# A change to a kernel

A Trainium2 kernel in Tile for eight cores. Each change is traced through the code before it is run; then its result is given, and at the end why.

## The inputs

From the reference program:

~~~python
kernel_name = 'mk_xattn_seq_d2_seqx_r4_41b850'
~~~

The reference program's inputs, by name, type and shape, before any split over the cores:

~~~text
x: bfloat16 [8, 512, 256]
ctx_1024: bfloat16 [8, 1024, 256]
L0_xattn_W_qkv: bfloat16 [768, 256]
L0_xattn_b_qkv: bfloat16 [768]
L0_xattn_W_o: bfloat16 [256, 256]
L0_xattn_b_o: bfloat16 [256]
L0_xattn_ln_gamma: bfloat16 [256]
L0_xattn_ln_beta: bfloat16 [256]
L1_xattn_Wq: bfloat16 [256, 256]
L1_xattn_bq: bfloat16 [256]
L1_xattn_Wk: bfloat16 [256, 256]
L1_xattn_bk: bfloat16 [256]
L1_xattn_Wv: bfloat16 [256, 256]
L1_xattn_bv: bfloat16 [256]
L1_xattn_Wo: bfloat16 [256, 256]
L1_xattn_bo: bfloat16 [256]
L1_xattn_ln_gamma: bfloat16 [256]
L1_xattn_ln_beta: bfloat16 [256]
~~~

## The kernel

This version passes the check below.

~~~python
import concourse.bass as bass
from concourse import mybir
BF = mybir.dt.bfloat16
F32 = mybir.dt.float32
I32 = mybir.dt.int32
ALU = mybir.AluOpType
ACTF = mybir.ActivationFunctionType
AX = mybir.AxisListType
ET = mybir.EngineType
ALL8 = ("core_a", "core_b", "hbm")
GROUPS = [list(range(8))]
def input_shard_spec():
    return {"x": (ALL8, None, None), "ctx_1024": (ALL8, None, None)}
def kernel(tc, ins, outs):
    from contextlib import ExitStack
    import struct
    nc = tc.nc
    P = 128
    NQT, NKT, QB = 4, 8, 256
    two_ones = struct.unpack("<f", struct.pack("<I", 0x3F803F80))[0]
    V, A, G, T, S = nc.vector, nc.scalar, nc.gpsimd, nc.tensor, nc.sync
    with ExitStack() as es:
        const = es.enter_context(tc.tile_pool(name="const", bufs=1))
        work = es.enter_context(tc.tile_pool(name="work", bufs=2))
        pp = es.enter_context(tc.tile_pool(name="pp", bufs=7))
        es.enter_context(tc.manual_schedule(engines={ET.PE, ET.Activation, ET.DVE, ET.SP}))
        ct = lambda shape, dt, name: const.tile(shape, dt, name=name)
        wt = lambda shape, dt, name: work.tile(shape, dt, name=name, tag=name)
        wqkv = [ct([P, 2, 256], BF, f"wqkv{i}") for i in range(3)]
        wsrc = ins["L0_xattn_W_qkv"][:, :].rearrange("(t p) c -> p t c", p=P)
        ctx = [ct([P, 4, 256], BF, f"ctx{i}") for i in range(2)]
        csrc = ins["ctx_1024"][0, :, :].rearrange("(p t) c -> p t c", p=P)
        xs = [ct([P, 2, 256], BF, f"xs{i}") for i in range(2)]
        xsrc = ins["x"][0, :, :].rearrange("(p t) c -> p t c", p=P)
        bqkv = ins["L0_xattn_b_qkv"]
        csplit = lambda ap: ap.rearrange("(c p) -> c p", p=P)
        brow0 = ct([6, P], BF, "brow0")
        S.dma_start(out=ctx[0][:], in_=csrc[:, 0:4, :])
        A.dma_start(out=wqkv[1][:], in_=wsrc[:, 2:4, :])
        S.dma_start(out=xs[0][:], in_=xsrc[:, 0:2, :])
        A.dma_start(out=wqkv[0][:], in_=wsrc[:, 0:2, :])
        S.dma_start(out=brow0[:], in_=csplit(bqkv[:]))
        A.dma_start(out=ctx[1][:], in_=csrc[:, 4:8, :])
        S.dma_start(out=wqkv[2][:], in_=wsrc[:, 4:6, :])
        A.preload_act_table_set("natural_log_exp_and_others")
        S.dma_start(out=xs[1][:], in_=xsrc[:, 2:4, :])
        u32 = lambda ap: ap.bitcast(F32)
        ident = ct([P, P], BF, "ident")
        G.memset(u32(ident[:]), two_ones)
        G.affine_select(out=ident[:], in_=ident[:], compare_op=ALU.is_equal, fill=0.0, base=0,
                        pattern=[[-1, P]], channel_multiplier=1)
        wqT = [ct([P, 2, 2, 2, 4, 2, 16], BF, f"wqT{l}") for l in range(2)]
        V.memset(u32(wqT[0][:].rearrange("p c a e j f d -> p (c a e j f d)")), 0.0)
        vaug = [[ct([P, 2, 16, 32], BF, f"vaug{l}_{k}") for k in range(NKT // 2)] for l in range(2)]
        for k in range(NKT // 2):
            G.memset(u32(vaug[0][k][:].rearrange("p k h e -> p (k h) e"))[:, :, 8:16], two_ones)
        brow1 = ct([10, P], BF, "brow1")
        for k, n in enumerate(("bq", "bk", "ln_gamma", "ln_beta", "bv")):
            G.dma_start(out=brow1[2 * k:2 * k + 2, :], in_=csplit(ins["L1_xattn_" + n][:]))
        wo = [ct([P, 2, 256], BF, f"wo{l}") for l in range(2)]
        S.dma_start(out=wo[0][:], in_=ins["L0_xattn_W_o"][:, :].rearrange("(t p) c -> p t c", p=P))
        w1 = {"Wo": wo[1]}
        for n in ("Wk", "Wv", "Wq"):
            w1[n] = ct([P, 2, 256], BF, "w1" + n)
        for n in ("Wk", "Wv", "Wq", "Wo"):
            S.dma_start(out=w1[n][:], in_=ins["L1_xattn_" + n][:, :].rearrange("(t p) c -> p t c", p=P))
        bc = {}
        for n, key in (("bo0", "L0_xattn_b_o"), ("g0", "L0_xattn_ln_gamma"), ("b0", "L0_xattn_ln_beta"), ("bo1", "L1_xattn_bo")):
            bc[n] = ct([P, 256], BF, "bc_" + n)
            S.dma_start(out=bc[n][:], in_=ins[key][:].partition_broadcast(P))
        ones = ct([P, P], F32, "ones")
        G.memset(ones[:], 1.0)
        G.memset(u32(wqT[1][:].rearrange("p c a e j f d -> p (c a e j f d)")), 0.0)
        wop = [ct([P, 2, 4, 4, 32], BF, f"wop{l}") for l in range(2)]
        for l in range(2):
            G.memset(u32(wop[l][:].rearrange("p o g j e -> p (o g j e)")), 0.0)
        for k in range(NKT // 2):
            G.memset(u32(vaug[1][k][:].rearrange("p k h e -> p (k h) e"))[:, :, 8:16], two_ones)
        bT0 = ct([P, 6], F32, "bT0")
        bT1 = ct([P, 10], F32, "bT1")
        qb = [ct([P, 2, 2], F32, f"qb{l}") for l in range(2)]
        emask = ct([P, 2], F32, "emask")
        def bias_cols(l, alloc=None):
            src, n, dst = ((brow0, 6, bT0), (brow1, 10, bT1))[l]
            ps = (alloc or mtile)(n, BF)
            T.transpose(ps[:], src[:], ident[0:n, 0:n])
            V.tensor_copy(dst[:], ps[:])
            V.tensor_tensor(qb[l][:], dst[:, 0:2].unsqueeze(2).to_broadcast([P, 2, 2]),
                            emask[:].unsqueeze(1).to_broadcast([P, 2, 2]), ALU.mult)
        def copy(out, in_, eng):
            A.copy(out, in_) if eng is A else eng.tensor_copy(out, in_)
        ctxT = [ct([P, 2, 512], BF, f"ctxT{i}") for i in range(2)]
        xT = [ct([P, 2, QB], BF, f"xT{i}") for i in range(2)]
        kT = [[ct([P, 1024], BF, f"kT{l}_{a}") for a in range(2)] for l in range(2)]
        qT = [[[ct([P, 2, QB], BF, f"qT{l}_{b}_{a}") for a in range(2)] for b in range(2)] for l in range(2)]
        turn, main = [0], {}
        def on(bank, n, dt):
            return (bank if dt == F32 else bank.bitcast(dt))[:, 0:n]
        def mtile(n, dt):
            turn[0] ^= 1
            return on(main["misc"][turn[0]][:], n, dt)
        def bank(ap):
            return lambda n, dt: on(ap, n, dt)
        def t_ctx(i, c, eng, alloc=mtile):
            ps = alloc(512, BF)
            for k in range(4):
                T.transpose(ps[:, k * P:(k + 1) * P], ctx[i][:, k, c * P:(c + 1) * P], ident[:])
            copy(ctxT[i][:, c, :], ps[:], eng)
        def t_x(i, eng, alloc=mtile):
            ps = alloc(512, BF)
            for c in range(2):
                for k in range(2):
                    T.transpose(ps[:, (2 * c + k) * P:(2 * c + k + 1) * P], xs[i][:, k, c * P:(c + 1) * P], ident[:])
            copy(xT[i][:].rearrange("p c q -> p (c q)"), ps[:], eng)
        def t_w(src, dst, eng, alloc=mtile):
            ps = alloc(512, BF)
            for c in range(2):
                for o in range(2):
                    T.transpose(ps[:, (2 * c + o) * P:(2 * c + o + 1) * P], src[:, o, c * P:(c + 1) * P], ident[:])
            copy(dst[:].rearrange("p c o -> p (c o)"), ps[:], eng)
        def t_wq(src, dst, engs, halves=(0, 1), alloc=mtile):
            n = len(halves)
            ps = alloc(256 * n, BF)
            for c in range(2):
                for k, o in enumerate(halves):
                    T.transpose(ps[:, (n * c + k) * P:(n * c + k + 1) * P], src[:, o, c * P:(c + 1) * P], ident[:])
            v = ps[:].rearrange("p (c n j e d) -> p c n j e d", c=2, n=n, j=4, e=2)
            for e in range(2):
                for k, o in enumerate(halves):
                    copy(dst[:, :, o, e, :, e, :], v[:, :, k, :, e, :], engs[e])
        def t_wh(src, dst, o, eng, alloc=mtile):
            ps = alloc(256, BF)
            for c in range(2):
                T.transpose(ps[:, c * P:(c + 1) * P], src[:, o, c * P:(c + 1) * P], ident[:])
            copy(dst[:, :, o * P:(o + 1) * P], ps[:].rearrange("p (c o) -> p c o", c=2), eng)
        def evac(out, ps, scale, b, eng):
            if eng is A:
                A.activation(out, ps, ACTF.Identity, bias=b, scale=(1.0 if scale is None else scale))
            elif scale is None:
                V.tensor_scalar(out, ps, b, None, ALU.add)
            else:
                V.tensor_scalar(out, ps, scale, b, ALU.mult, ALU.add)
        def proj_k(l, a, lo, n, w, scale, eng, alloc=mtile):
            ps = alloc(n, F32)
            h, r = lo // 512, lo % 512
            for c in range(2):
                T.matmul(ps[:], w[:, c, a * P:(a + 1) * P], ctxT[h][:, c, r:r + n], start=(c == 0), stop=(c == 1))
            evac(kT[l][a][:, lo:lo + n], ps[:], scale, (bT0, bT1)[l][:, 2 + a:3 + a], eng)
        def q_mm(l, a, e, srcT, ps):
            for c in range(2):
                T.matmul(ps, wqT[l][:, c, a, e].rearrange("p j f d -> p (j f d)"), srcT[:, c, :], start=(c == 0), stop=(c == 1))
        def proj_q1(l, b, a, e, srcT, scale, eng, alloc=mtile):
            ps = alloc(QB, F32)
            q_mm(l, a, e, srcT, ps[:])
            evac(qT[l][b][a][:, e, :], ps[:], scale, qb[l][:, a, e:e + 1], eng)
        def proj_q(l, b, a, srcT, scale, alloc=mtile):
            ps = alloc(2 * QB, F32)
            for e in range(2):
                q_mm(l, a, e, srcT, ps[:, e * QB:(e + 1) * QB])
            v = ps[:].rearrange("p (e q) -> p e q", e=2)
            bias = qb[l][:, a, :].unsqueeze(2).to_broadcast([P, 2, QB])
            if scale is None:
                V.tensor_tensor(qT[l][b][a][:], v, bias, ALU.add)
            else:
                V.scalar_tensor_tensor(qT[l][b][a][:], v, scale, bias, ALU.mult, ALU.add)
        def proj_v(l, kp, w, scale, eng, alloc=mtile):
            ps = alloc(512, F32)
            for kk in range(2):
                kt = 2 * kp + kk
                for c in range(2):
                    T.matmul(ps[:, kk * 256:(kk + 1) * 256], ctxT[kt // 4][:, c, (kt % 4) * P:(kt % 4 + 1) * P], w[:, c, :], start=(c == 0), stop=(c == 1))
            o = vaug[l][kp][:, :, :, 0:16]
            v = ps[:].rearrange("p (k h d) -> p k h d", k=2, d=16)
            if scale is None:
                copy(o, v, eng)
            else:
                V.tensor_scalar(o, v, scale, None, ALU.mult)
        plain = [(g, kp) for g in range(4) for kp in range(4)]
        first = [(g, kp) for h in range(2) for g in range(2) for kp in (2 * h, 2 * h + 1)] + plain[8:]
        short = [(g, kp) for g in range(4) for kp in range(2)]
        blocks = {(0, 0): (0, 256, first), (0, 1): (256, 256, plain), (1, 0): (0, 256, plain), (1, 1): (256, 128, short), (1, 2): (384, 128, short)}
        units = [(l, b, g, kp, j) for (l, b), (_, _, order) in blocks.items() for g, kp in order for j in range(4)]
        pvord = list(range(0, 8)) + list(range(16, 24)) + list(range(8, 16)) + list(range(24, len(units)))
        steps, p0 = [], 0
        while p0 < len(units):
            n = min(2 if len(steps) % 2 else 3, len(units) - p0)
            steps.append(list(range(p0, p0 + n)))
            p0 += n
        onT, where = {}, {}
        def scores(s):
            st = main["st2"] if s % 2 else main["st3"]
            for kk in range(4):
                for i, u in enumerate(steps[s]):
                    l, b, g, kp, j = units[u]
                    q0, nq, _ = blocks[(l, b)]
                    if kk * nq < 512:
                        kt = kp * (512 // nq) + kk
                        T.matmul(st[:, i, kk * nq:(kk + 1) * nq], kT[l][g // 2][32 * j:32 * j + 32, kt * P:(kt + 1) * P],
                                 qT[l][q0 // QB][g // 2][32 * j:32 * j + 32, g % 2, q0 % QB:q0 % QB + nq], start=True, stop=True)
        def expo(s):
            n = len(steps[s])
            st = main["st2"] if s % 2 else main["st3"]
            pt = pp.tile([P, n, 512], BF, name=f"pt{s % 2}", tag=f"pt{s % 2}")
            A.activation(pt[:], st[:, 0:n], ACTF.Exp, scale=0.25)
            for i, u in enumerate(steps[s]):
                where[u] = (pt, i)
        def norm(l, b, g):
            n = blocks[(l, b)][1]
            a = main["acc"][:, 0:n]
            t1 = wt([P, n // 32, 32], F32, f"t1_{n}")
            V.transpose(t1[:].rearrange("p b e -> p (b e)"), a)
            rec = wt([P, n // 32, 1], F32, f"rec_{n}")
            V.reciprocal(rec[:], t1[:, :, 16:17])
            t2 = wt([P, n // 32, 32], BF, f"t2_{n}")
            V.tensor_tensor(t2[:], t1[:], rec[:].to_broadcast([P, n // 32, 32]), ALU.mult)
            V.transpose(onT[(l, b)][:, g, :], t2[:].rearrange("p b e -> p (b e)"))
        def pv(us):
            l, b, g = units[us[0]][:3]
            n = blocks[(l, b)][1]
            if (l, b) not in onT:
                onT[(l, b)] = ct([P, 4, n], BF, f"onT{l}_{b}")
            w = 512 // n
            for kk in range(w):
                for u in us:
                    kp, j = units[u][3:]
                    pt, i = where[u]
                    h = (g // 2) * 8 + 2 * j + g % 2
                    kt = kp * w + kk
                    T.matmul(main["acc"][32 * j:32 * j + 32, 0:n], vaug[l][kt // 2][:, kt % 2, h, :], pt[:, i, kk * n:(kk + 1) * n],
                             start=(kt == 0), stop=(kt == NKT - 1))
            if (kp + 1) * w == NKT and j == 3:
                norm(l, b, g)
        def out_proj(o, w, t, alloc=mtile):
            ps = alloc(256, F32)
            for g in range(4):
                T.matmul(ps[:], o[:, g, t * P:(t + 1) * P], w[:, g, :], start=(g == 0), stop=(g == 3))
            return ps
        woT = [ct([P, 4, 256], BF, f"woT{l}") for l in range(2)]
        woTp = [ct([P, 2, 256], BF, f"woTp{l}") for l in range(2)]
        bof = [ct([P, 256], F32, f"bof{l}") for l in range(2)]
        def wo_pad(l, src):
            for o in range(2):
                for a in range(2):
                    G.tensor_copy(wop[l][:, o, 2 * a:2 * a + 2, :, 0:16].rearrange("p e j d -> p j e d"),
                                  src[:, o, a * P:(a + 1) * P].rearrange("p (j e d) -> p j e d", e=2, d=16))
        def t_wo(l, eng):
            ps = mtile(1024, BF)
            for g in range(4):
                for o in range(2):
                    T.transpose(ps[:, (2 * g + o) * P:(2 * g + o + 1) * P], wop[l][:, o, g].rearrange("p j e -> p (j e)"), ident[:])
            copy(woT[l][:].rearrange("p g o -> p (g o)"), ps[:], eng)
        bvl = [ct([P, 2, P], BF, f"bvl{l}") for l in range(2)]
        def bv_lhs(l):
            for c in range(2):
                V.tensor_copy(bvl[l][:, c, :], (bT0[:, 4 + c:5 + c], bT1[:, 8 + c:9 + c])[l].to_broadcast([P, P]))
        def bo_fold(l, scale, bcast):
            ps = mtile(256, F32)
            for c in range(2):
                T.matmul(ps[:], bvl[l][:, c, :], woTp[l][:, c, :], start=(c == 0), stop=(c == 1))
            if scale is None:
                V.tensor_tensor(bof[l][:], ps[:], bcast[:], ALU.add)
            else:
                V.scalar_tensor_tensor(bof[l][:], ps[:], scale, bcast[:], ALU.mult, ALU.add)
        xb0 = [ct([P, 2, 256], F32, f"xb0_{b}") for b in range(2)]
        xb1 = [ct([P, 2, 256], F32, f"xb1_{b}") for b in range(2)]
        gam, tern = {}, {}
        QN = ("Wk", "Wv", "Wq", "Wo")
        part, gm = ct([P, 4], F32, "part"), ct([P, 4], F32, "gm")
        thr = ct([P, 2, 4], F32, "thr")
        def quant_sum(i):
            V.tensor_reduce(part[:, i:i + 1], w1[QN[i]][:].rearrange("p t c -> p (t c)"), AX.X, ALU.add, apply_absolute_value=True)
        def quant_thr():
            ps = mtile(4, F32)
            T.matmul(ps[:], ones[:], part[:], start=True, stop=True)
            V.tensor_scalar(gm[:], ps[:], 1.0 / 65536, None, ALU.mult)
            V.tensor_scalar(thr[:, 0, :], gm[:], 1e-5, 0.5, ALU.add, ALU.mult)
            V.tensor_scalar(thr[:, 1, :], gm[:], 1e-5, -0.5, ALU.add, ALU.mult)
            for i, n in enumerate(QN):
                gam[n] = gm[:, i:i + 1]
        def quant(i):
            n = QN[i]
            lt = wt([P, 2, 256], BF, "lt")
            V.tensor_scalar(lt[:], w1[n][:], thr[:, 1, i:i + 1], None, ALU.is_lt)
            tr = ct([P, 2, 256], BF, "tern" + n)
            fl = lambda t: t[:].rearrange("p t c -> p (t c)")
            V.scalar_tensor_tensor(fl(tr), fl(w1[n]), thr[:, 0, i:i + 1], fl(lt), ALU.is_gt, ALU.subtract)
            tern[n] = tr
        mhalf = ct([P, 2, 1], F32, "mhalf")
        G.memset(mhalf[:], -0.5)
        def rstd(var, name):
            v, r = wt([P, 2, 1], F32, name + "v"), wt([P, 2, 1], F32, name)
            G.tensor_scalar(v[:], var, 1e-5, None, ALU.add)
            G.tensor_tensor(r[:], v[:], mhalf[:], ALU.pow)
            return r
        mid = {}
        def mid0(b, tt):
            if tt == 0:
                mid[b] = wt([P, 2, 256], F32, "z"), wt([P, 2, 2], F32, "mv")
            z, mv = mid[b]
            ps = out_proj(onT[(0, b)], woT[0], tt)
            V.tensor_tensor(z[:, tt, :], ps[:], xb0[b][:, tt, :], ALU.add)
            st = wt([P, 6], F32, "st6")
            V.bn_stats(st[:], z[:, tt, :])
            V.bn_aggr(mv[:, tt, :], st[:])
        def mid1(b):
            z, mv = mid[b]
            r0 = rstd(mv[:, :, 1:2], "r0")
            mid[b] = z, mv, r0, wt([P, 2, 256], F32, "x1"), wt([P, 2, 2], F32, "mv1")
        def mid1x(b, tt):
            z, mv, r0, x1, mv1 = mid[b]
            V.tensor_scalar(x1[:, tt, :], z[:, tt, :], mv[:, tt, 0:1], r0[:, tt, :], ALU.subtract, ALU.mult)
            G.tensor_tensor(x1[:, tt, :], x1[:, tt, :], bc["g0"][:], ALU.mult)
            G.tensor_tensor(x1[:, tt, :], x1[:, tt, :], bc["b0"][:], ALU.add)
        def mid1s(b, tt):
            z, mv, r0, x1, mv1 = mid[b]
            st = wt([P, 6], F32, "st7")
            V.bn_stats(st[:], x1[:, tt, :])
            V.bn_aggr(mv1[:, tt, :], st[:])
            G.tensor_tensor(xb1[b][:, tt, :], x1[:, tt, :], bof[1][:], ALU.add)
        def mid1n(b):
            z, mv, r0, x1, mv1 = mid[b]
            r1 = rstd(mv1[:, :, 1:2], "r1")
            xn = wt([P, 2, 256], BF, "xn")
            for tt in range(2):
                V.tensor_scalar(xn[:, tt, :], x1[:, tt, :], mv1[:, tt, 0:1], r1[:, tt, :], ALU.subtract, ALU.mult)
            mid[b] = xn
        def mid2(b):
            xn = mid[b]
            xnT = wt([P, 2, QB], BF, "xnT")
            ps = mtile(2 * QB, BF)
            for c in range(2):
                for tt in range(2):
                    T.transpose(ps[:, (2 * c + tt) * P:(2 * c + tt + 1) * P], xn[:, tt, c * P:(c + 1) * P], ident[:])
            for c in range(2):
                V.tensor_scalar(xnT[:, c, :], ps[:, c * QB:(c + 1) * QB], bT1[:, 4 + c:5 + c], bT1[:, 6 + c:7 + c], ALU.mult, ALU.add)
            mid[b] = xnT
        outv = outs[0][:, :, :].rearrange("r (p t) c -> p r t c", p=P)
        def finish(b):
            q0, n, _ = blocks[(1, b)]
            nt, t0 = n // P, q0 // P
            y = ct([P, nt * 256], BF, f"y{b}")
            for tt in range(nt):
                ps = out_proj(onT[(1, b)], woT[1], tt)
                V.scalar_tensor_tensor(y[:, tt * 256:(tt + 1) * 256], ps[:], gam["Wo"], xb1[q0 // QB][:, (t0 + tt) % 2, :], ALU.mult, ALU.add)
            every = ct([P, 8, nt * 256], BF, f"every{b}")
            with tc.collective(replica_groups=GROUPS, shared_outs=[every[:]], sems=1) as cc:
                (recv,) = cc.sems
                cc.remote_dma_broadcast_einops(every[:], y[:], remote_sem=recv, repeat="R p f -> S p R f")
                cc.wait_inc(recv, 16, acquire=[every[:]])
            for r0 in range(0, 8, 4):
                S.dma_start(out=outv[:, r0:r0 + 4, t0:t0 + nt, :],
                            in_=every[:, r0:r0 + 4, :].rearrange("p r (t c) -> p r t c", c=256))
        wkT = [ct([P, 2, 256], BF, f"wkT{l}") for l in range(2)]
        wvT = [ct([P, 2, 256], BF, f"wvT{l}") for l in range(2)]
        V.tensor_reduce(emask[:], ident[:].rearrange("p (j e d) -> p e j d", j=4, e=2), AX.XY, ALU.add)
        with tc.tile_pool(name="pro", bufs=1, space=bass.MemoryType.PSUM) as pro:
            pb = [pro.tile([P, 512], F32, name=f"pb{i}") for i in range(8)]
            on_ = lambda i: bank(pb[i][:])
            t_ctx(0, 0, V, on_(0))
            t_ctx(0, 1, A, on_(1))
            t_wh(wqkv[1], wkT[0], 0, V, on_(6))
            t_x(0, A, on_(2))
            t_wq(wqkv[0], wqT[0], [V, V], (0,), on_(7))
            bias_cols(0, on_(5))
            proj_k(0, 0, 0, 256, wkT[0], None, V, on_(3))
            proj_q1(0, 0, 0, 0, xT[0], None, A, on_(4))
            proj_k(0, 0, 256, 256, wkT[0], None, A, on_(6))
            proj_q1(0, 0, 0, 1, xT[0], None, V, on_(7))
            t_wh(wqkv[1], wkT[0], 1, V, on_(5))
        psum = es.enter_context(tc.tile_pool(name="psum", bufs=1, space=bass.MemoryType.PSUM, reuse_waits="tile"))
        main["st3"] = psum.tile([P, 3, 512], F32, name="st3")
        main["st2"] = psum.tile([P, 2, 512], F32, name="st2")
        main["acc"] = psum.tile([P, 512], F32, name="accb")
        main["misc"] = [psum.tile([P, 512], F32, name=f"misc{i}") for i in range(2)]
        scores(0)
        scores(1)
        t_wq(wqkv[0], wqT[0], [V, V], (1,))
        F = lambda f, *a: (lambda: f(*a))
        v0 = lambda kp: F(proj_v, 0, kp, wvT[0], None, V)
        k0 = lambda a, h: F(proj_k, 0, a, 512 * h, 512, wkT[0], None, V)
        q0 = lambda b, a: F(proj_q, 0, b, a, xT[b], None)
        k1 = lambda a, h: (lambda: proj_k(1, a, 512 * h, 512, wkT[1], gam["Wk"], V))
        v1 = lambda kp: (lambda: proj_v(1, kp, wvT[1], gam["Wv"], V))
        q1 = lambda b, a: (lambda: proj_q(1, b, a, mid[b], gam["Wq"]))
        pvq = []
        for i in range(0, len(pvord), 5):
            for u in pvord[i:i + 5]:
                if pvq and pvq[-1][0] == i and units[pvq[-1][1][0]][:3] == units[u][:3]:
                    pvq[-1][1].append(u)
                else:
                    pvq.append((i, [u]))
        behind = [False]
        def pv_next():
            i, us = pvq[0]
            if all(u in where for u in us):
                pvq.pop(0)
                pv(us)
                behind[0] = bool(pvq) and pvq[0][0] == i
        def xb():
            bo_fold(0, None, bc["bo0"])
            for t in range(NQT):
                G.tensor_tensor(xb0[t // 2][:, t % 2, :], xs[t // 2][:, t % 2, :], bof[0][:], ALU.add)
        wo_pad(0, wo[0])
        bg = {
            0: [F(t_ctx, 1, 0, V), F(t_ctx, 1, 1, V)],
            1: [k0(0, 1)],
            2: [F(t_w, wqkv[2], wvT[0], V)],
            3: [v0(0)],
            4: [v0(1)],
            5: [pv_next, v0(2)],
            6: [v0(3)],
            7: [pv_next, k0(1, 0)],
            8: [q0(0, 1)],
            9: [pv_next, k0(1, 1)],
            10: [pv_next],
            11: [pv_next, F(t_x, 1, V)],
            12: [pv_next, q0(1, 0)],
        }
        def at(m, *fs):
            bg.setdefault(m, []).extend(fs)
        def sums(*ks):
            for k in ks:
                quant_sum(k)
        for s in range(13, 110, 2):
            at(s, pv_next)
        def bo1():
            t_w(tern["Wo"], woTp[1], V)
            bo_fold(1, gam["Wo"][:], bc["bo1"])
        tw = lambda n, dst: (lambda: t_w(tern[n], dst, V))
        for k, fs in enumerate([
            [F(bias_cols, 1), F(bv_lhs, 0)], [q0(1, 1), F(sums, 0)], [F(t_w, wo[0], woTp[0], V), F(sums, 1)], [F(t_wo, 0, V)], [F(sums, 2, 3), F(bv_lhs, 1)], [xb],
            [quant_thr], [F(quant, 0)], [F(quant, 1)], [tw("Wk", wkT[1]), F(quant, 3), lambda: wo_pad(1, tern["Wo"])], [tw("Wv", wvT[1])], [F(quant, 2)], [k1(0, 0)],
            [lambda: t_w(tern["Wo"], woTp[1], V)], [F(mid0, 0, 0)], [F(mid0, 0, 1), F(mid1, 0)], [lambda: t_wq(tern["Wq"], wqT[1], [V, V])],
            [lambda: bo_fold(1, gam["Wo"], bc["bo1"]), F(mid1x, 0, 0)], [F(mid1x, 0, 1), k1(0, 1)], [v1(0)], [F(mid1s, 0, 0), F(mid1s, 0, 1)], [v1(1)], [F(mid1n, 0)], [v1(2)], [F(mid2, 0)], [F(t_wo, 1, V)],
            [q1(0, 0)], [v1(3)], [k1(1, 0)], [k1(1, 1)], [q1(0, 1)]]):
            at(13 + k, *fs)
        at(54, F(mid0, 1, 0))
        at(55, F(mid0, 1, 1), F(mid1, 1))
        at(57, F(mid1x, 1, 0), F(mid1x, 1, 1))
        at(60, F(mid1s, 1, 0), F(mid1s, 1, 1))
        at(63, F(mid1n, 1))
        at(66, F(mid2, 1))
        at(68, q1(1, 0))
        at(70, q1(1, 1))
        at(80, F(finish, 0))
        at(93, F(finish, 1))
        ns = len(steps)
        for s in range(ns):
            expo(s)
            if s + 2 < ns:
                scores(s + 2)
            if behind[0]:
                pv_next()
            for f in bg.get(s, []):
                f()
        while pvq:
            pv_next()
        finish(2)
~~~

## The check

Each version is built for the chip and then run in the instruction-level simulator with its race detector on. The run must end, and the outputs must be finite and agree with the reference within bounds. A version can fail by a data race, a semaphore race, a deadlock, NaN or inf, wrong values, a read of memory that it has not written, or a refusal by the build. The simulator fills memory that was never written with NaN and refuses most reads of bytes that still belong to an earlier tile. Tile gives a tile its slot at its first write; tiles of one tag take their slots in the order in which the code first writes them, while other ready work may be reordered; a deadlock over slots is found when the kernel is built.

## Change 1, to the kernel above

~~~diff
--- before.py
+++ after.py
@@ -316,9 +316,10 @@
             st = wt([P, 6], F32, "st7")
             V.bn_stats(st[:], x1[:, tt, :])
             V.bn_aggr(mv1[:, tt, :], st[:])
-            G.tensor_tensor(xb1[b][:, tt, :], x1[:, tt, :], bof[1][:], ALU.add)
         def mid1n(b):
             z, mv, r0, x1, mv1 = mid[b]
+            for tt in range(2):
+                G.tensor_tensor(xb1[b][:, tt, :], x1[:, tt, :], bof[1][:], ALU.add)
             r1 = rstd(mv1[:, :, 1:2], "r1")
             xn = wt([P, 2, 256], BF, "xn")
             for tt in range(2):
@@ -382,74 +383,84 @@
         k1 = lambda a, h: (lambda: proj_k(1, a, 512 * h, 512, wkT[1], gam["Wk"], V))
         v1 = lambda kp: (lambda: proj_v(1, kp, wvT[1], gam["Wv"], V))
         q1 = lambda b, a: (lambda: proj_q(1, b, a, mid[b], gam["Wq"]))
-        pvq = []
-        for i in range(0, len(pvord), 5):
-            for u in pvord[i:i + 5]:
-                if pvq and pvq[-1][0] == i and units[pvq[-1][1][0]][:3] == units[u][:3]:
-                    pvq[-1][1].append(u)
-                else:
-                    pvq.append((i, [u]))
-        behind = [False]
+        pvq = [pvord[i:i + 4] for i in range(0, len(pvord), 4)]
         def pv_next():
-            i, us = pvq[0]
-            if all(u in where for u in us):
-                pvq.pop(0)
-                pv(us)
-                behind[0] = bool(pvq) and pvq[0][0] == i
+            if pvq and all(u in where for u in pvq[0]):
+                pv(pvq.pop(0))
+        def backlog():
+            n = 0
+            while n < len(pvq) and all(u in where for u in pvq[n]):
+                n += 1
+            return n
         def xb():
             bo_fold(0, None, bc["bo0"])
             for t in range(NQT):
                 G.tensor_tensor(xb0[t // 2][:, t % 2, :], xs[t // 2][:, t % 2, :], bof[0][:], ALU.add)
         wo_pad(0, wo[0])
-        bg = {
-            0: [F(t_ctx, 1, 0, V), F(t_ctx, 1, 1, V)],
-            1: [k0(0, 1)],
-            2: [F(t_w, wqkv[2], wvT[0], V)],
-            3: [v0(0)],
-            4: [v0(1)],
-            5: [pv_next, v0(2)],
-            6: [v0(3)],
-            7: [pv_next, k0(1, 0)],
-            8: [q0(0, 1)],
-            9: [pv_next, k0(1, 1)],
-            10: [pv_next],
-            11: [pv_next, F(t_x, 1, V)],
-            12: [pv_next, q0(1, 0)],
-        }
+        bg = {}
         def at(m, *fs):
             bg.setdefault(m, []).extend(fs)
         def sums(*ks):
             for k in ks:
                 quant_sum(k)
-        for s in range(13, 110, 2):
-            at(s, pv_next)
         def bo1():
             t_w(tern["Wo"], woTp[1], V)
             bo_fold(1, gam["Wo"][:], bc["bo1"])
         tw = lambda n, dst: (lambda: t_w(tern[n], dst, V))
-        for k, fs in enumerate([
-            [F(bias_cols, 1), F(bv_lhs, 0)], [q0(1, 1), F(sums, 0)], [F(t_w, wo[0], woTp[0], V), F(sums, 1)], [F(t_wo, 0, V)], [F(sums, 2, 3), F(bv_lhs, 1)], [xb],
-            [quant_thr], [F(quant, 0)], [F(quant, 1)], [tw("Wk", wkT[1]), F(quant, 3), lambda: wo_pad(1, tern["Wo"])], [tw("Wv", wvT[1])], [F(quant, 2)], [k1(0, 0)],
-            [lambda: t_w(tern["Wo"], woTp[1], V)], [F(mid0, 0, 0)], [F(mid0, 0, 1), F(mid1, 0)], [lambda: t_wq(tern["Wq"], wqT[1], [V, V])],
-            [lambda: bo_fold(1, gam["Wo"], bc["bo1"]), F(mid1x, 0, 0)], [F(mid1x, 0, 1), k1(0, 1)], [v1(0)], [F(mid1s, 0, 0), F(mid1s, 0, 1)], [v1(1)], [F(mid1n, 0)], [v1(2)], [F(mid2, 0)], [F(t_wo, 1, V)],
-            [q1(0, 0)], [v1(3)], [k1(1, 0)], [k1(1, 1)], [q1(0, 1)]]):
-            at(13 + k, *fs)
+        at(0, F(t_ctx, 1, 0, V), F(t_ctx, 1, 1, V))
+        at(1, k0(0, 1))
+        at(2, F(t_w, wqkv[2], wvT[0], V))
+        at(3, v0(0))
+        at(4, v0(1))
+        at(5, k0(1, 0))
+        at(6, v0(2))
+        at(7, q0(0, 1))
+        at(9, v0(3))
+        at(11, k0(1, 1))
+        at(13, F(t_x, 1, V), F(bias_cols, 1), F(bv_lhs, 0))
+        at(15, q0(1, 0))
+        at(17, q0(1, 1))
+        at(19, F(t_w, wo[0], woTp[0], V), F(sums, 0))
+        at(21, F(t_wo, 0, V), F(sums, 1))
+        at(23, xb, F(sums, 2, 3), F(bv_lhs, 1))
+        at(25, quant_thr, F(quant, 0))
+        at(27, F(mid0, 0, 0))
+        at(29, F(mid0, 0, 1), F(mid1, 0))
+        at(30, F(quant, 1))
+        at(31, tw("Wk", wkT[1]), F(mid1x, 0, 0))
+        at(32, F(quant, 3), lambda: wo_pad(1, tern["Wo"]))
+        at(33, tw("Wv", wvT[1]), F(mid1x, 0, 1))
+        at(34, F(quant, 2))
+        at(35, k1(0, 0))
+        at(37, tw("Wo", woTp[1]), F(mid1s, 0, 0), F(mid1s, 0, 1))
+        at(39, lambda: bo_fold(1, gam["Wo"], bc["bo1"]), F(mid1n, 0))
+        at(41, lambda: t_wq(tern["Wq"], wqT[1], [V, V]), F(mid2, 0))
+        at(43, q1(0, 0))
+        at(45, k1(0, 1))
+        at(47, v1(0))
+        at(49, v1(1))
+        at(51, v1(2))
+        at(53, v1(3))
         at(54, F(mid0, 1, 0))
         at(55, F(mid0, 1, 1), F(mid1, 1))
-        at(57, F(mid1x, 1, 0), F(mid1x, 1, 1))
-        at(60, F(mid1s, 1, 0), F(mid1s, 1, 1))
+        at(57, k1(1, 0), F(mid1x, 1, 0), F(mid1x, 1, 1))
+        at(59, q1(0, 1))
+        at(61, k1(1, 1), F(mid1s, 1, 0), F(mid1s, 1, 1))
         at(63, F(mid1n, 1))
-        at(66, F(mid2, 1))
-        at(68, q1(1, 0))
-        at(70, q1(1, 1))
-        at(80, F(finish, 0))
+        at(65, F(t_wo, 1, V))
+        at(67, F(mid2, 1))
+        at(69, q1(1, 0))
+        at(71, q1(1, 1))
+        at(81, F(finish, 0))
         at(93, F(finish, 1))
         ns = len(steps)
         for s in range(ns):
             expo(s)
             if s + 2 < ns:
                 scores(s + 2)
-            if behind[0]:
+            if s >= 6 and s % 2 == 0:
+                pv_next()
+            if s >= 6 and backlog() >= 2:
                 pv_next()
             for f in bg.get(s, []):
                 f()
~~~

### Trace

1. The diff, hunk by hunk.
   - `mid1s` / `mid1n`: the GpSimd add into `xb1[b]` moves to the head of `mid1n`. It touches `x1`, `bof[1]` and `xb1`.
   - `pvq`: lists of four units replace the runs of five split at a group change. `behind` goes, and `backlog()` is new. It touches `main["acc"]`, `vaug`, the pt tiles and `onT`.
   - `bg`: every background item gets a new step number, and the `pv_next` entries leave it. It touches the `misc` banks, `vaug`, `kT`, `qT` and the weights.
   - Main loop: `pv_next()` runs on even s from 6, and again when `backlog() >= 2`, both before `for f in bg.get(s, [])`.

2. The moved add. Is `bof[1]` written before it is read? `bo_fold(1, ...)` stands at 39 in front of `F(mid1n, 0)`, and for b=1 `mid1n` runs at 63. `x1` was finished by `mid1x` at 31 and 33, or at 57. `mid[b]` is still the five-tuple on entry, and `mid[b] = xn` comes last. All operands are SBUF, which suits GpSimd. The moved read is sound.

3. Shape of the work. The units number 64+64+64+32+32 = 256. Steps take 3 and 2 units in turn: s0 holds 0-2, s1 3-4, s2 5-7, s3 8-9, s4 10-12, s5 13-14, s6 15-17, s7 18-19, s8 20-22, s9 23-24, s10 25-27. That gives 103 steps, the last with one unit.
   `pvord` is 0-7, 16-23, 8-15, 24 onward, so the lists of four are: list 0 = 0-3, list 1 = 4-7, list 2 = 16-19, list 3 = 20-23, list 4 = 8-11, list 5 = 12-15, list 6 = 24-27.
   Under `first`, units 0-7 are g0 with kp 0 and 1, and units 16-23 are g0 with kp 2 and 3. Each list is one (g, kp) with j from 0 to 3, so `j == 3` at the end of `pv` holds and, for n = 256, `norm` runs after kp 3.

4. Is accumulation in `acc` still correct? Each j writes its own 32 partitions, with `start=(kt == 0)` once and later kt without it. The Trainium skill's PSUM page puts the written-bits per bank and 32-partition quadrant, so four open groups on four quadrants do not clear one another. g0 goes through kp 0 to 3 (lists 0, 1, 2, 3) before g1 begins (lists 4, 5, 6, ...), so no group is interrupted.

5. Which pv lists run at which step, against the writers of `vaug[0]`? `pv` reads `vaug[l][kt // 2]` with kt = kp * 2 + kk for n = 256, so list kp reads `vaug[0][kp]`. The writers are `at(3, v0(0))`, `at(4, v0(1))`, `at(6, v0(2))`, `at(9, v0(3))`.
   - s=6: `where` holds 0-17. The even call pops list 0, kp 0, which was written at 3. List 1 is ready and list 2 is not (18 and 19 are missing), so backlog is 1. Then bg runs v0(2).
   - s=7: `where` holds 0-19. Lists 1 and 2 are ready, backlog is 2, and list 1 is popped, kp 1, written at 4.
   - s=8: `where` holds 0-22. The even call pops list 2, kp 2, written at 6. List 3 lacks unit 23, so backlog is 0.
   - s=9: `expo(9)` adds 23 and 24. List 3 (20-23), list 4 (8-11) and list 5 (12-15) are all ready, and list 6 is not. Backlog is 3, so `if s >= 6 and backlog() >= 2:` pops list 3, kp 3. It reads `vaug[0][3]` for kt 6 and 7.
   - Only after that does step 9 reach `for f in bg.get(s, [])`, which runs v0(3).

6. Are the bytes written by something else first? The only other writer of `vaug[0][3]` is `G.memset(u32(...)[:, :, 8:16], two_ones)`. In fp32 words 8 to 15 of 16 that is bf16 columns 16 to 31. Columns 0 to 15 of every head come only from `o = vaug[l][kp][:, :, :, 0:16]` in `proj_v`. The matmul takes `vaug[l][kt // 2][:, kt % 2, h, :]`, all 32 columns, as its stationary operand.
   Half of that operand is therefore unwritten when the eight matmuls of list 3 read it.

7. Could scheduling put the copy of `v0(3)` first? Dependencies follow the traced order: the matmuls are traced earlier, so the later write gets a write-after-read edge and must follow them. The matmuls have no edge to it as a read-after-write. PE is also under `manual_schedule`, and the projection matmuls of `v0(3)` are issued after them. The premature read is on every schedule. `const` has one buffer per tile and nothing occupied these slots before, so the bytes are fresh memory filled with NaN, not stale data of another tile.

8. Consequence. `acc` rows 32j to 32j+15 become NaN for g0. The `norm` for g0 is issued in the same call, because (kp+1)*2 equals 8 at kp 3. Row 16, the sum, comes from the memset ones and stays finite, yet the product is NaN in rows 0-15 and travels through `onT` and `mid0` to the outputs.

9. Could slots of pt deadlock at the build before this? With seven buffers per parity it is enough that the tile of step s is released by step s+14. Units 8-15 sit in steps 3 to 6. At s=10 `where` reaches 27, the even call pops list 4, backlog is then 2 (lists 5 and 6), and list 5 is popped. They are free well before step 17. Later, every two steps bring five units, while one list of four plus the catch-up call keeps the backlog near one. No slot cycle appears.

10. Remaining moves, with writers against readers.
    - `kT[0][0]` second half at 1, while unit 16 is scored at s=4.
    - `kT[0][1]` at 5 and 11, and `q0(0,1)` at 7; units 32 and 40 are scored at s=10 and s=14.
    - `q0(1,0)` at 15, after `t_x(1)` at 13; unit 64 sits in step 25 and is scored at 23.
    - Unit 63 lands in step 25, and its list is popped by 26, before `mid0(0,0)` at 27.
    - Layer 1: unit 128 is in step 51 and is scored at 49; q1 at 43 and k1 at 35 and 45 precede it. v1 runs from 47 to 53, and kp 3 is first needed near 57.
    - Unit 160 is scored at 62, after 57, 59 and 61. Unit 192 is scored near 74, after 69 and 71.
    - `quant(3)` at 32 precedes `tw("Wo")` at 37, and `quant(2)` at 34 precedes 41.
    None of these reads ahead of its writer.

11. Weighing. One fault is certain: the catch-up call at s=9 reads columns 0-15 of `vaug[0][3]` before `at(9, v0(3))` writes them. The forecast is failure by a read of never-written memory; NaN in the outputs would be the same fault seen later.

Verdict before the run: it reads memory that it has not written, or goes out of bounds (chance of passing: 3 in 100).

### Result

The version read memory that it had not written, or went out of bounds.

~~~text
concourse.bass_interp.WorkerFailure: Worker process crashed during simulation: 1 (exit code 1), 2 (exit code 1), 3 (exit code 1), 4 (exit code 1), 5 (exit code 1), 6 (exit code 1), 7 (exit code 1), 8 (exit code 1)
Worker 1 raised RuntimeError: Attempt to read data for sbuf tensor vaug0_3_131 (id: 20) accessed memory that's partially uninitialized
(The other workers' errors are in this exception's `raised`, and on stderr.)
~~~

## Trying a fix

Step 5 found this fault. The message's `vaug0_3_131`, partially uninitialized, is its `vaug[0][3]`: list 3 reads it at s=9, before `at(9, v0(3))`. The values must be written by step 8. Moving that one entry keeps the lists of four and the catch-up call.

~~~diff
--- before.py
+++ after.py
@@ -416,5 +416,5 @@
         at(6, v0(2))
         at(7, q0(0, 1))
-        at(9, v0(3))
+        at(8, v0(3))
         at(11, k0(1, 1))
         at(13, F(t_x, 1, V), F(bias_cols, 1), F(bv_lhs, 0))
~~~

At step 8 `v0(3)` is traced before step 9 pops list 3, so its matmuls wait for the copy. Its operands exist: `ctxT[1]` from step 0 and `wvT[0]` from step 2. Pops recounted later find no other early reader: list 15 goes at 26 before `mid0` at 27, list 31 at 52 before 54, list 47 at 78 before 81. No tile is added. A hidden second fault is the remaining risk. Chance of passing: 93 in 100.

The patched version passed the check.

The pass confirms, in simulation only, with no chip run of the patched version, that tracing `v0(3)` one step earlier cures the fault. Besides putting the write before its reader, it only moves the matmuls and the copy of `v0(3)` one step earlier in the traced order, so its matmuls now also stand ahead of `scores(11)`. Of the change it takes back nothing but that one step in the place of `v0(3)`. "The values must be written by step 8" is too strict: they must be traced before the pop at s=9, so running step 9's background items ahead of the catch-up call would also serve.

## Why change 1 failed

The rule comes from the code's order: a read traced before its writer gets no wait on it, and the later write must follow the read. Before the change, `6: [v0(3)]` came ahead of `expo(8)`, which makes unit 20, the first of g0 with kp 3, available. A chip would be harmed too: by the code, leftover SBUF bytes would stand in place of V in the group's sums (not run).

The trace in hindsight. Steps 5 and 6 decided it: the backlog of 3 at s=9, and the memset reaching only columns 16-31. One clause of step 1 is false: not every background item gets a new step number, since the items of steps 0 to 4 and, among others, `F(mid0, 1, 0)` at 54 and `F(finish, 1)` at 93 keep theirs; the verdict does not rest on it.

Recounted: step 25 holds units 63 and 64, and the list 60-63 is popped at s=26, before `mid0` at 27. Unit 128 is in step 51, 160 in 64, 192 in 76, in line with step 10. The NaN path of step 8 was not run, since the read was refused first. The pass of the patched version, which differs in one line, agrees in simulation with what steps 2, 4, 9 and 10 conclude. No second fault showed.

To carry over. When consumers move from fixed steps to a catch-up rule driven by a backlog count, simulate the count step by step and compare each first pop with the step that traces its operand's writer, including which of the two comes first inside one step.
